# A change to a kernel

A Trainium2 kernel in raw Bass. Each change is traced through the code before it is run; then its result is given, and at the end why.

## The inputs

From the reference program:

~~~python
kernel_name = 'mk_cond_seq_d2_seqx_r4_0ed798'
~~~

The reference program's inputs, by name, type and shape:

~~~text
x: float32 [8, 512, 256]
itok_B_0_15: int32 [8]
itok_B_34_63: int32 [8]
fside_Bx16xSxS_0: float32 [8, 16, 512, 512]
mask_Bx1xSxS_bk0: bool [8, 1, 512, 512]
L0_cond_down_W: float32 [64, 256]
L0_cond_down_b: float32 [64]
L0_cond_up_W: float32 [256, 64]
L0_cond_up_b: float32 [256]
L0_cond_expert_W: float32 [16, 64, 64]
L0_cond_expert_b: float32 [16, 64]
L0_cond_domain_emb: float32 [16, 64]
L0_cond_ln_gamma: float32 [256]
L0_cond_ln_beta: float32 [256]
L1_cond_W_ada: float32 [256, 512]
L1_cond_b_ada: float32 [512]
L1_cond_Wq: float32 [256, 256]
L1_cond_bq: float32 [256]
L1_cond_Wk: float32 [256, 256]
L1_cond_bk: float32 [256]
L1_cond_Wv: float32 [256, 256]
L1_cond_bv: float32 [256]
L1_cond_Wo: float32 [256, 256]
L1_cond_bo: float32 [256]
L1_cond_W1: float32 [256, 1024]
L1_cond_b1: float32 [1024]
L1_cond_W2: float32 [1024, 256]
L1_cond_b2: float32 [256]
L1_cond_g2: float32 [256]
L1_cond_beta2: float32 [256]
~~~

## The kernel

This version passes the check below. Parts that the changes do not touch are left out, as marked.

~~~python
from contextlib import ExitStack
import numpy as np
import concourse.bass as bass
from concourse import mybir
F32 = mybir.dt.float32
BF16 = mybir.dt.bfloat16
I32 = mybir.dt.int32
U8 = mybir.dt.uint8
ALU = mybir.AluOpType
ACT = mybir.ActivationFunctionType
P = 128
B, S, D = 8, 512, 256
H, HD = 16, 16
A, E = 64, 16
F = 1024
EPS = 1e-5
CH = 256
NCH = B * S // CH
CT = D // P
FT = F // P
GH = 4
# ... lines 22 to 24 left out
KT = S // P
# ... lines 26 to 30 left out
K_SLOTS = 5
# ... lines 32 to 34 left out
PE_AT = dict(up=0.3, v=(1.0, 2.0), q=(8.6, 10.0), xt1=12.6, k=(15.6, 16.3), down=(24.3, 25.3),
             pv=(13.6, 21.6, 29.6, 5.6), spread=(22.3, 6.3))
# ... lines 37 to 39 left out
SP_AT = dict(tail=1.0, x=3.0, q=13.6, stack=(17.0, 19.0, 26.0), mask=12.0, mod=12.3, xt=27.0, k=19.6,
             keys=(20.3, 22.0, 27.0))
# ... lines 42 to 48 left out
VEC = {"bq": 0, "bk": 2, "g2": 4, "beta2": 6, "b1": 8, "down_b": 16, "freq": 17}
# ... lines 50 to 56 left out
    return dict(attn=0 <= i < NCH, prev=1 <= i <= NCH, nxt=0 <= i + 1 < NCH, pre=0 <= i + 2 < NCH,
                qv=0 <= i + 1 < NCH, down=i % 2 == 1 and 0 <= i + 3 < NCH)
# ... lines 59 to 84 left out
def wait(eng, sem, value):
    if value <= 0:
        return
    eng.wait_ge(sem, value)
# ... lines 89 to 105 left out
def build(nc, x, x_t, t_tok, e_tok, bias, mask, downT, upT, up_b, experts, gamma, beta,
# ... lines 107 to 114 left out
    q_d = dram("q_parts", (NCH, 2, 3, P, CH), BF16)
    k_d = dram("k_parts", (NCH, 2, K_SLOTS, P, CH), BF16)
# ... lines 117 to 119 left out
    with ExitStack() as ctx:
# ... lines 121 to 124 left out
        def sem(name):
            return ctx.enter_context(nc.semaphore(name))
        ident = sb("ident", [P, P])
        down_w = sb("down_w", [P, CT, A])
        fold = sb("fold", [A + 1, B, D])
        wq_s = sb("wq_s", [P, CT, D])
        wk_s = sb("wk_s", [P, CT, D])
        wv_s = sb("wv_s", [P, CT, D])
        wo_s = sb("wo_s", [P, CT, D])
# ... lines 134 to 139 left out
        b2_r = sb("b2_r", [P, D])
        vec = sb("vec", [P, 18])
        nbq = sb("nbq", [P, 2])
# ... lines 143 to 149 left out
        pT = [sb(f"pT{g}", [P, GH, KT, CH]) for g in range(2)]
# ... lines 151 to 153 left out
        xT1 = [sb(f"xT1{n}", [P, CT, CH]) for n in range(2)]
        h2 = sb("h2", [A + 1, S])
        mod = sb("mod", [P, 2 * D])
        xm = sb("xm", [P, 2, D])
        xs = sb("xs", [P, XR, 2, D])
        qb = sb("qb", [P, 3, 2 * CH], BF16)
        kb = [sb(f"kb{n}", [P, 3, 2 * CH], BF16) for n in range(2)]
# ... lines 161 to 182 left out
        tb = sb("tb", [P, B], BF16)
        tb2 = sb("tb2", [P, B], BF16)
        pt0 = pT[0][:, :, :, :].rearrange("p h k q -> p (h k q)")
        w_ada_s = pt0[:, 0:1024].rearrange("p (j n) -> p j n", j=2)
# ... lines 187 to 196 stand in the diff
        shift_w = spare[:, F + P:F + 3 * P].rearrange("p (c n) -> p c n", n=P)
        shift_c = spare[:, F + 3 * P:F + 3 * P + CT]
        sc = [ps("sc0"), ps("sc1")]
        tp = [ps("tp0"), ps("tp1")]
        pv = ps("pv")
        la, lb, lc = ps("la"), ps("lb"), ps("lc")
        def norm_bank(a):
            return sc[0] if a == 1 else la
        def q_bank(c):
            return tp[0] if c == 0 else lb
        def v_bank(c):
# ... lines 208 to 213 stand in the diff
            return hn if a == 1 else xm
        def w1_bank(f, p):
            banks = {NCH - 1: (lc, sc[0], sc[1], tp[0]), NCH - 2: (lc, lb, lc, lb), NCH - 3: (lc, lb, lc, lc)}
            return banks.get(f, (lc, lc, lc, lc))[p]
        def w1_fix_bank(half):
            return (lc, la)[half]
        def inverse_bank(ri):
            return sc[0] if ri == 2 * NCH - 1 else pv
        def tanh_of(f, p):
# ... lines 223 to 240 stand in the diff
            def load(sem_name, pairs):
                for dst, src in pairs:
                    sp.dma_start(dst, src).then_inc(s[sem_name], 16)
            def load_bias(n):
                wait(sp, s["pt_ready"], 2 * (n - NB) + 2)
                i, hh = n // H, n % H
                sp.dma_start(bias_s[:, n % NB, :, :], bias_v[(i // 2) * H + head_of(hh), i % 2]
                             ).then_inc(bias_in[n % NB], 16)
            def load_mask(i):
                wait(sp, s["mask_ready"], i)
                sp.dma_start(mask_raw[:, :, :], mask_v[i // 2, i % 2]).then_inc(s["mask_in"], 16)
            def store_queries(c):
                sp.wait_ge(s["d_q"], c + 1)
                for m in range(2):
                    sp.dma_start(q_d[c, m].rearrange("n p t -> p n t"), qb[:, :, m * CH:(m + 1) * CH]
                                 ).then_inc(s["q_out"], 16)
            def store_keys(c):
                sp.wait_ge(s["d_k"], c + 1)
                for m in range(2):
                    cols = slice(m * CH, (m + 1) * CH)
                    sp.dma_start(k_d[c, m, 0:3].rearrange("n p t -> p n t"), kb[c % 2][:, :, cols]
# ... lines 262 to 270 stand in the diff
                                 q_rows[i, g % 2, 0:n, GH * (g // 2):GH * (g // 2) + GH, :]).then_inc(stq_in[g], 16)
            def load_half_keys(b, g, e):
                wait(sp, s["sc_ready"], TI * (2 * b - 1) + TG * (g + 1))
                sp.wait_ge(k_out[g % 2], 32 * (2 * b + e + 1))
                for row, parts, k0 in RUNS:
                    n = parts * HD
                    sp.dma_start(stk[row:row + n, e, GH * g:GH * g + GH, :],
                                 k_rows[2 * b + e, g % 2, k0 * HD:k0 * HD + n, GH * (g // 2):GH * (g // 2) + GH, :]
                                 ).then_inc(stk_in[g], 16)
            def load_keys(b, g):
                load_half_keys(b, g, 0)
                load_half_keys(b, g, 1)
            def load_x(a):
                wait(sp, s["d_x1"], 1 if a == 2 else a if a > 2 else 0)
                if a == 1:
                    sp.dma_start(outb[:, :].rearrange("p (j n) -> p j n", j=2), x_v[a]).then_inc(s["x1_in"], 16)
                else:
                    sp.dma_start(xin[:, :, :], x_v[a]).then_inc(s["x_in"], 16)
            def load_xt(b):
# ... lines 290 to 296 stand in the diff
                load(done, [(ew_all[:, b, :], experts[bass.ds(e, 1)].rearrange("e a o -> (e a) o"))])
            load("vec_in", [(e_i[:, :], e_tok.to_broadcast([P, B])), (t_i[:, :], t_tok.to_broadcast([P, B])),
                            (vec[:, :], vecs), (ident[:, :], ident_in)])
            load("down_in", [(down_w[:, :, :], downT.rearrange("(c p) a -> p c a", p=P))])
            load_xt(0)
            load("up_in", [(up_w[0:A], upT), (up_w[A:A + 1], up_b)])
            sp.wait_ge(s["idx_ready"], 1)
            load_expert(0, "expert0_in")
# ... lines 305 to 339 stand in the diff
                a, c = i + 2, i + 1
                AT = SP_AT
                def steps(t, at):
                    n = H * i + int(t) // 2 + 5
# ... lines 344 to 365 left out
                    for f in range(max(0, i - 2), min(i, NCH)):
                        if at == ffn_at(f)["store"]:
                            sp.wait_ge(s["d_out"], f + 1)
                            sp.dma_start(out_v[f], outb[:, :].rearrange("p (j n) -> p j n", j=2)
                                         ).then_inc(s["out_out"], 16)
# ... lines 371 to 375 left out
        def _(pool):
            count = [0]
            def link(ins):
                count[0] += 1
                ins.then_inc(s["pool_chain"], 1)
                pool.wait_ge(s["pool_chain"], count[0])
# ... lines 382 to 384 left out
            def mask_head(i, hh):
                n = H * i + hh
                pool.wait_ge(bias_in[n % NB], 16 * (n // NB + 1))
                pool.wait_ge(s["mask_ready"], i + 1)
                tile = bias_s[:, n % NB, :, :]
                pool.tensor_tensor(tile, mask_f[:, :, :], tile, ALU.subtract).then_inc(s["masked"], 1)
            def convert_mask(i):
                pool.wait_ge(s["mask_in"], 16 * (i + 1))
                wait(pool, s["masked"], H * i)
                pool.tensor_scalar(mask_f[:, :, :], mask_raw[:, :, :], MASKED, 0.0, ALU.mult, ALU.add
                                   ).then_inc(s["mask_ready"], 1)
# ... lines 396 to 403 left out
            def inverse1(a):
                pool.wait_ge(s["d_mv1"], a + 1)
                wait(pool, s["d_xm"], a - 1)
                rsqrt(mv1[a % 2][:, :, 1], rs1[a % 2][:, :]).then_inc(s["g_rs1"], 1)
            def residual(a):
                pool.wait_ge(s["d_xm"], a + 1)
                wait(pool, s["d_x2"], a - XR + 1)
                if a == 0:
# ... lines 412 to 422 stand in the diff
                a, m = i + 2, i - 1
                AT = POOL_AT
                for hh in range(H + 1):
# ... lines 426 to 433 left out
                    if i > 0 and hh == (9 if i == NCH - 1 else AT["rs2"]):
                        pool.wait_ge(s["d_mv2"], m + 1)
                        wait(pool, s["d_hn"], m)
                        rsqrt(mv2[:, :, 1], rs2[:, :]).then_inc(s["g_rs2"], 1)
                        pool.wait_ge(s["a_x2"], m + 1)
                        pool.wait_ge(s["b2_in"], 16)
# ... lines 440 to 446 stand in the diff
        def _(pe):
            def transposes(dst, src, done):
                for ct in range(CT):
# ... lines 450 to 453 left out
            def adapter_down(b, ct):
                if ct == 0:
                    pe.wait_ge(s["xt_in"], 16 * (b + 1))
                    wait(pe, s["a_gelu"], b)
                last = pe.matmul(lc[0:A, :], down_w[:, ct, :], xT[:, ct, :], start=(ct == 0), stop=(ct == CT - 1))
                if ct == CT - 1:
                    last.then_inc(s["p_down"], 1)
# ... lines 461 to 467 left out
            def turn_rows(a):
                pe.wait_ge(s["d_xm"], a + 1)
# ... lines 470 to 475 left out
            def queries(c, mt):
                last = project(q_bank(c), wq_s, c, mt)
                if mt == 1:
                    last.then_inc(s["p_q"], 1)
            def keys(c, mt):
                last = project(k_bank(c), wk_s, c, mt)
                if mt == 1:
                    last.then_inc(s["p_k"], 1)
            def values(c, j):
                for ct in range(CT):
                    last = pe.matmul(v_bank(c)[:, j * D:(j + 1) * D], xT1[c % 2][:, ct, j * P:(j + 1) * P],
# ... lines 487 to 495 stand in the diff
                last.then_inc(s["emb_sum"], 1)
            def turn_experts(b0, b1, done):
# ... lines 498 to 503 stand in the diff
            pe.wait_ge(s["down_in"], 16)
            adapter_down(0, 0)
            adapter_down(0, 1)
            pe.wait_ge(s["eff0"], 1)
            turn_experts(0, 1, "turned0")
            pe.wait_ge(s["up_in"], 32)
            pe.wait_ge(s["spread0"], 1)
            fold_expert(0, tp[1], 0).then_inc(s["fold_sum"], 1)
# ... lines 512 to 548 stand in the diff
            def body(i, attn, prev, nxt, pre, qv, down):
                a, c = i + 2, i + 1
                AT = PE_AT
                def norm_steps(t):
                    if pre and t == AT["up"]:
                        wait(pe, s["a_xt1"], a)
                        wait(pe, s["d_out"], i - 2)
# ... lines 556 to 560 left out
                    if qv and t in AT["v"]:
                        if t == AT["v"][0]:
                            pe.wait_ge(s["a_xt1"], c + 1)
                            pe.wait_ge(s["d_k"], c + 1)
                            wait(pe, s["a_hT"], i - 1)
                        values(c, AT["v"].index(t))
                    if pre and t in AT["k"]:
                        if t == AT["k"][0]:
                            pe.wait_ge(s["a_xt1"], a + 1)
                            pe.wait_ge(s["d_q"], c + 1)
# ... lines 571 to 578 left out
                def shift_sums(half):
                    cols = slice(half * 512, (half + 1) * 512)
# ... lines 581 to 683 left out
                def score(t):
                    hh, j = t // 2, t % 2
# ... lines 686 to 698 left out
                if i == 1:
                    pe.wait_ge(s["wo_in"], 16)
# ... lines 701 to 709 left out
        def _(act):
            def adapter_gelu(b):
                act.wait_ge(s["p_down"], b + 1)
                wait(act, s["p_up"], 2 * b)
                act.activation(h2[0:A, :], lc[0:A, :], ACT.Gelu, bias=vec[0:A, VEC["down_b"]:VEC["down_b"] + 1]
                               ).then_inc(s["a_gelu"], 1)
            def copy_rows(a):
                act.wait_ge(s["p_xt1"], a + 1)
                wait(act, s["p_q"], a - 1)
                wait(act, s["p_k"], a - 1)
                act.copy(xT1[a % 2][:, :, :].rearrange("p c n -> p (c n)"), norm_bank(a)[:, :]
                         ).then_inc(s["a_xt1"], 1)
            def queries(c, part):
                if part == 0:
                    act.wait_ge(s["p_q"], c + 1)
                    wait(act, s["q_out"], 32 * c)
                    for mt in range(2):
                        cols = slice(mt * CH, (mt + 1) * CH)
                        last = act.activation(qb[:, 0, cols], q_bank(c)[:, cols], ACT.Identity, bias=nbq[:, mt:mt + 1])
                    last.then_inc(s["a_q0"], 1)
                else:
                    act.wait_ge(s["d_qr"], c + 1)
                    act.copy(qb[:, 1, :], q_bank(c)[:, :]).then_inc(s["a_q1"], 1)
            def keys(c, part):
                if part == 0:
                    act.wait_ge(s["p_k"], c + 1)
                    wait(act, k_out[0], 32 * (c - 1))
                    wait(act, k_out[1], 32 * (c - 1))
                    for mt in range(2):
                        cols = slice(mt * CH, (mt + 1) * CH)
                        last = act.activation(kb[c % 2][:, 0, cols], k_bank(c)[:, cols], ACT.Identity,
                                              bias=vec[:, VEC["bk"] + mt:VEC["bk"] + mt + 1])
                    last.then_inc(s["a_k0"], 1)
# ... lines 743 to 748 stand in the diff
            act.wait_ge(s["vec_in"], 64)
            load("norm_in", [(gamma_r[:, :], gamma.to_broadcast([P, D])), (beta_r[:, :], beta.to_broadcast([P, D]))])
            load("k_w_in", [(wk_s[:, :, :], wk.rearrange("(c p) n -> p c n", p=P))])
# ... lines 752 to 755 left out
            act.wait_ge(s["idx_ready"], 2)
            act.activation(sm[:, 12, :], sm[:, 11, :], ACT.Sin).then_inc(s["setup_act"], 1)
            act.wait_ge(s["setup_act"], 1)
            act.activation(sm[:, 13, :], sm[:, 12, :], ACT.Exp, scale=-1.0).then_inc(s["setup_act"], 1)
            act.wait_ge(s["turned"], 1)
            act.copy(ew_t[0:A, 1:B, 0:A], pv[0:A, A:B * A].rearrange("p (b o) -> p b o", o=A)).then_inc(s["spread"], 1)
            act.wait_ge(s["q_w_in"], 16)
            wqf = wq_s[:, :, :].rearrange("p c n -> p (c n)")
            act.activation(wqf, wqf, ACT.Identity, scale=-0.25).then_inc(s["scaled"], 1)
            act.wait_ge(s["fold_sum"], 2)
            act.copy(fold[:, 1, :], tp[1][0:A + 1, D:2 * D])
# ... lines 767 to 790 stand in the diff
                def norm_steps(t):
                    if qv and t in AT["q"]:
                        queries(c, AT["q"].index(t))
# ... lines 794 to 812 left out
                def mid_steps(m, at):
                    if at == mid_at(m)["copy"]:
                        act.wait_ge(s["d_mv2"], m + 1)
                        wait(act, s["d_out"], m - 1)
                        act.copy(x2s[m % 2][:, :], lb[:, :]).then_inc(s["a_x2"], 1)
                def steps(t, at):
                    norm_steps(t)
                    if i == 1 and t in W1_AT["scale"]:
                        ct = W1_AT["scale"].index(t)
                        act.wait_ge(s["p_w1_sums"], 2)
                        act.activation(w1_s[:, ct, :], w1_s[:, ct, :], ACT.Identity,
                                       scale=vec[:, VEC["g2"] + ct:VEC["g2"] + ct + 1]).then_inc(s["a_w1_scaled"], 1)
# ... lines 825 to 840 left out
                def soften(t):
                    hh, j = t // 2, t % 2
# ... lines 843 to 859 left out
        def _(dve):
# ... lines 861 to 866 left out
            def su(ins):
                step("setup_chain", ins)
                after("setup_chain")
            ef, ec, ok, bad = (sm[:, k, 0:B] for k in range(4))
            def indices():
# ... lines 872 to 874 left out
                dve.tensor_tensor(ok, ef, ec, ALU.is_equal).then_inc(s["idx_ready"], 1)
                dve.wait_ge(s["idx_ready"], 1)
                su(dve.tensor_scalar(bad, ok, -1.0, 1.0, ALU.mult, ALU.add))
            def angles():
                tf, q0, hi, lo, r, q1 = (sm[:, k, 0:B] for k in range(4, 10))
# ... lines 880 to 889 left out
            def turns_of_angles():
                q1, arg, turns = sm[:, 9, 0:B], sm[:, 10, :], sm[:, 14, :]
                freq = vec[:, VEC["freq"]:VEC["freq"] + 1]
                for j in range(2):
                    su(dve.tensor_scalar(arg[:, j * B:(j + 1) * B], q1, freq, None, ALU.mult))
                    su(dve.tensor_scalar(turns[:, j * B:(j + 1) * B], arg[:, j * B:(j + 1) * B],
                                         float(1 / TWO_PI), 0.25 * j, ALU.mult, ALU.add))
                su(dve.tensor_scalar(turns, turns, MAGIC, None, ALU.add))
                su(dve.tensor_scalar(turns, turns, MAGIC, None, ALU.subtract))
                for part in (C1, C2, C3):
                    su(dve.scalar_tensor_tensor(out=arg, in0=turns, scalar=-part, in1=arg, op0=ALU.mult, op1=ALU.add))
                su(dve.tensor_scalar(arg[:, B:2 * B], arg[:, B:2 * B], float(np.pi / 2), None, ALU.add))
                dve.tensor_scalar(sm[:, 11, :], arg, -PI_IN, PI_IN, ALU.max, ALU.min).then_inc(s["idx_ready"], 1)
            def gate_embedding():
# ... lines 904 to 910 stand in the diff
                badb = bad[0:A, b0:b1].unsqueeze(2).to_broadcast([A, n, A])
                su(dve.tensor_tensor(ew_all[:, b0:b1, 0:A + 1], ew_all[:, b0:b1, 0:A + 1], okb, ALU.mult))
                su(dve.tensor_tensor(ew_fin[:, b0:b1, :], ident[0:A, 0:A].unsqueeze(1).to_broadcast([A, n, A]),
                                     badb, ALU.mult))
                su(dve.tensor_tensor(ew_t[0:A, b0:b1, A], ew_all[:, b0:b1, A], ew_all[:, b0:b1, A + 1], ALU.add))
                dve.tensor_tensor(ew_fin[:, b0:b1, :], ew_fin[:, b0:b1, :], ew_all[:, b0:b1, 0:A], ALU.add
# ... lines 917 to 924 stand in the diff
                                     ALU.subtract))
                for ct in range(CT):
                    su(dve.tensor_scalar(shift_w[:, ct, :], ones, shift_c[:, ct:ct + 1], None, ALU.mult))
# ... lines 928 to 938 left out
            def scaled(bank, dst, scalar, op0, other, op1):
# ... lines 940 to 943 left out
            def add_residual(a):
                dve.wait_ge(s["p_up"], a + 1)
                if a == 1:
                    dve.wait_ge(s["x1_in"], 16)
                else:
                    dve.wait_ge(s["x_in"], 16 * max(a, 1))
                dve.tensor_tensor(norm_bank(a)[:, :], norm_bank(a)[:, :], rows_in(a), ALU.add).then_inc(s["d_x1"], 1)
# ... lines 951 to 955 left out
            def center(a):
                bank = norm_bank(a)
# ... lines 958 to 962 left out
            def normalize(a):
                bank = norm_bank(a)
# ... lines 965 to 969 left out
                row_stats("pre_chain", norm_bank(a), st[a % 2])
            def second_mean(a):
                mean_var("pre_chain", st[a % 2], mv1[a % 2], "d_mv1")
# ... lines 973 to 979 stand in the diff
                dve.wait_ge(s["g_rs1"], a + 1)
                after("pre_chain")
                if a > 1:
                    dve.wait_ge(s["p_xt1"], a)
                    dve.wait_ge(s["g_xs"], a)
                dst = rows_out(a)
                scaled(norm_bank(a), lambda j: dst[:, j, :], lambda j: rs1[a % 2][:, j:j + 1],
                       ALU.mult, mod[:, D:2 * D], ALU.add).then_inc(s["d_xm"], 1)
            def query_parts(c, part):
                bank = q_bank(c)
                if part == 0:
                    dve.wait_ge(s["a_q0"], c + 1)
                    for mt in range(2):
                        cols = slice(mt * CH, (mt + 1) * CH)
                        last = dve.scalar_tensor_tensor(out=bank[:, cols], in0=bank[:, cols], scalar=nbq[:, mt:mt + 1],
                                                        in1=qb[:, 0, cols], op0=ALU.add, op1=ALU.subtract)
                    last.then_inc(s["d_qr"], 1)
                else:
                    dve.wait_ge(s["a_q1"], c + 1)
                    dve.tensor_tensor(qb[:, 2, :], bank[:, :], qb[:, 1, :], ALU.subtract).then_inc(s["d_q"], 1)
            def key_parts(c, part):
                bank, b = k_bank(c), kb[c % 2]
                if part == 0:
                    dve.wait_ge(s["a_k0"], c + 1)
                    for mt in range(2):
                        cols = slice(mt * CH, (mt + 1) * CH)
                        last = dve.scalar_tensor_tensor(out=bank[:, cols], in0=bank[:, cols],
                                                        scalar=vec[:, VEC["bk"] + mt:VEC["bk"] + mt + 1],
                                                        in1=b[:, 0, cols], op0=ALU.add, op1=ALU.subtract)
                    last.then_inc(s["d_kr"], 1)
# ... lines 1010 to 1015 stand in the diff
                wait(dve, s["pv_done"], 2 * NG * (b - 1))
                if c == 0:
                    dve.wait_ge(s["pool_chain"], 3)
                dst = v_all[b % 2][:, 2 * (c % 2):2 * (c % 2) + 2, HD:].rearrange("p j (h e) -> p j h e", e=2 * HD)
                dve.tensor_tensor(dst[:, :, :, 0:HD],
                                  v_bank(c)[:, :].rearrange("p (j h d) -> p j h d", j=2, d=HD),
                                  bv_r[:, :].rearrange("p (h d) -> p h d", d=HD).unsqueeze(1).to_broadcast(
                                      [P, 2, H, HD]), ALU.add).then_inc(s["d_v"], 1)
            su(dve.memset(h2[A:A + 1, :], 1.0))
            su(dve.memset(ew_t[A:A + 1, :, 0:A], 0.0))
            su(dve.memset(ew_t[A:A + 1, :, A:A + 1], 1.0))
# ... lines 1027 to 1068 stand in the diff
            for ft in range(FT):
                ins = dve.tensor_scalar(b1_diag[:, ft, :], ident[:, :], vec[:, VEC["b1"] + ft:VEC["b1"] + ft + 1],
                                        None, ALU.mult)
            ins.then_inc(s["w1_parts"], 1)
            def body(i, attn, prev, nxt, pre, qv, down):
# ... lines 1074 to 1120 left out
                def w1_steps(t):
                    if t in W1_AT["lift"]:
                        half = W1_AT["lift"].index(t)
                        cols = slice(half * 512, (half + 1) * 512)
# ... lines 1125 to 1243 left out
~~~

## The check

Each version is built for the chip and then run in the instruction-level simulator with its race detector on. The run must end, and the outputs must be finite and agree with the reference within bounds. A version can fail by a data race, a semaphore race, a deadlock, NaN or inf, wrong values, a read of memory that it has not written, or a refusal by the build. The simulator fills memory that was never written with NaN and refuses most reads of bytes that still belong to an earlier tile.

## Change 1, to the kernel above

~~~diff
--- before.py
+++ after.py
@@ -187,10 +187,11 @@
         ew_all = pt0[0:A, 1024:1024 + B * (A + 2)].rearrange("p (b o) -> p b o", b=B)
         ew_fin = pt0[0:A, 1600:1600 + B * A].rearrange("p (b o) -> p b o", b=B)
         ew_t = pt0[0:A + 1, 2144:2144 + B * (A + 1)].rearrange("p (b o) -> p b o", b=B)
-        ada_r = pt0[0:B, 2688:3200]
+        ada_r = pt0[:, 2688:3200]
         emb_s = pt0[0:B, 3200:3712]
         sm = pt0[:, 3712:3968].rearrange("p (k n) -> p k n", n=2 * B)
         up_w = pT[1][0:A + 1, 0, 0, :]
+        emb0 = pT[1][:, 0, 1, :].rearrange("p (j n) -> p j n", j=2)
         spare = act_s[:, :, :].rearrange("p f n -> p (f n)")
         b1_diag = spare[:, 0:F].rearrange("p (f n) -> p f n", n=P)
         ones = spare[:, F:F + P]
@@ -208,6 +209,9 @@
             return tp[1] if c == 0 else lb
         def k_bank(c):
             return sc[1] if c == 1 else lb
+        def early_bank(what, m):
+            return {("k0", 0): lb, ("k1", 0): sc[1], ("q0", 0): tp[0],
+                    ("k0", 1): la, ("k1", 1): sc[0], ("q0", 1): pv}[what, m]
         def rows_in(a):
             return outb[:, :] if a == 1 else xin[:, :, :].rearrange("p j n -> p (j n)")
         def rows_out(a):
@@ -223,18 +227,19 @@
             return mask_f[:, p % 2, :] if f == NCH - 1 else th[:, :]
         names = """
             vec_in down_in ada_in up_in norm_in k_w_in q_w_in v_w_in b2_in wo_in ffn_w_in expert0_in experts_in
-            idx_ready setup_act setup_chain eff0 eff silu_ready emb_sum emb_ready emb_out turned0 turned spread0
+            idx_ready setup_act setup_chain eff0 eff emb_sum emb_ready emb_out turned0 turned spread0
             spread fold_sum folded scaled w1_parts p_w1_sums a_w1_scaled d_w1 mask_in mask_ready masked
             sc_ready smax probs pt_ready copied_v copied_a pv_done x_in x1_in xt_in p_down
             a_gelu p_up d_x1 d_mv0 g_rs0 mod_in d_mv1 g_rs1 d_xm p_xt1 a_xt1 p_q p_k a_q0 a_q1 a_k0 a_k1
             d_qr d_kr d_q d_k p_v d_v g_xs q_out pre_chain mid_chain pool_chain
             d_recip a_wide p_rin a_rin d_ctx p_wo d_x2 a_x2 d_mv2 g_rs2 d_hn p_ht a_hT g_x2 p_w1 a_th d_act
-            p_w2 d_out out_out""".split()
+            p_w2 d_out out_out eff_parts emb0_ready emb0_sum half_p half_hi half_rest half_mid half_lo""".split()
         s = {n: sem(n) for n in names}
         bias_in = [sem(f"bias_in{n}") for n in range(NB)]
         stq_in = [sem(f"stq_in{g}") for g in range(NG)]
         stk_in = [sem(f"stk_in{g}") for g in range(NG)]
         k_out = [sem(f"k_out{m}") for m in range(2)]
+        q0_out = sem("q0_out")
         block = ctx.enter_context(nc.Block())
         @block.sync
         def _(sp):
@@ -262,9 +267,19 @@
                                  ).then_inc(k_out[m], 16)
                     sp.dma_start(k_d[c, m, 3:5].rearrange("n p t -> p n t"), kb[c % 2][:, 0:2, cols]
                                  ).then_inc(k_out[m], 16)
+            def store_early_keys(c, m):
+                if m == 0:
+                    sp.wait_ge(s["half_lo"], c + 1)
+                else:
+                    sp.wait_ge(s["d_k"], c + 1)
+                cols = slice(m * CH, (m + 1) * CH)
+                sp.dma_start(k_d[c, m, 0:3].rearrange("n p t -> p n t"), kb[c][:, :, cols]).then_inc(k_out[m], 16)
+                sp.dma_start(k_d[c, m, 3:5].rearrange("n p t -> p n t"), kb[c][:, 0:2, cols]).then_inc(k_out[m], 16)
             def load_queries(i, g):
                 wait(sp, s["sc_ready"], TI * (i - 1) + TG * (g + 1))
                 sp.wait_ge(s["q_out"], 32 * (i + 1))
+                if i == 0:
+                    sp.wait_ge(q0_out, 16)
                 for row, parts, _ in RUNS:
                     n = parts * HD
                     sp.dma_start(stq[row:row + n, GH * g:GH * g + GH, :],
@@ -290,7 +305,8 @@
                 wait(sp, s["p_down"], b)
                 sp.dma_start(xT[:, :, :], xt_v[b]).then_inc(s["xt_in"], 16)
             def load_mod(b):
-                wait(sp, s["d_xm"], 2 * b)
+                sp.wait_ge(s["emb_out"], 16)
+                sp.wait_ge(s["d_xm"], 2 * b)
                 sp.dma_start(mod[:, :], emb_d[b:b + 1].to_broadcast([P, 2 * D])).then_inc(s["mod_in"], 16)
             def load_expert(b, done):
                 e = sp.value_load(idx_i[0:1, b:b + 1], min_val=0, max_val=E - 1)
@@ -305,35 +321,33 @@
             load_x(0)
             load_x(1)
             load("ada_in", [(w_ada_s, w_ada.rearrange("(c p) n -> p c n", p=P)),
-                            (ada_r, b_ada.to_broadcast([B, 2 * D]))])
+                            (ada_r, b_ada.to_broadcast([P, 2 * D]))])
             for b in range(1, B):
                 load_expert(b, "experts_in")
             load_xt(1)
+            load_mask(0)
+            for n in range(4):
+                load_bias(n)
             sp.wait_ge(s["emb_ready"], 1)
             load("emb_out", [(emb_d, emb_s)])
-            sp.wait_ge(s["emb_out"], 16)
-            load_mod(0)
-            load("b2_in", [(b2_r[:, :], b2.to_broadcast([P, D]))])
-            load_mask(0)
-            load_bias(0)
-            load_bias(1)
-            store_keys(0)
+            store_early_keys(0, 0)
+            store_early_keys(1, 0)
             load_half_keys(0, 0, 0)
-            store_keys(1)
             load_half_keys(0, 0, 1)
             load_x(2)
-            load_bias(2)
+            store_early_keys(0, 1)
+            store_early_keys(1, 1)
+            load_keys(0, 1)
             load_queries(0, 1)
-            load_keys(0, 1)
             load_mod(1)
-            load_bias(3)
-            load_queries(0, 2)
-            load_keys(0, 2)
             load_bias(4)
             load_bias(5)
-            load("wo_in", [(wo_s[:, :, :], wo.rearrange("(c p) n -> p c n", p=P))])
+            load_keys(0, 2)
+            load_queries(0, 2)
+            load("b2_in", [(b2_r[:, :], b2.to_broadcast([P, D]))])
             load_bias(6)
             load_bias(7)
+            load("wo_in", [(wo_s[:, :, :], wo.rearrange("(c p) n -> p c n", p=P))])
             load("ffn_w_in", [(w1_s[:, :, :], w1.rearrange("(c p) n -> p c n", p=P)),
                              (w2_s[:, :, :], w2.rearrange("(c p) n -> p c n", p=P))])
             def body(i, attn, prev, nxt, pre, qv, down):
@@ -412,11 +426,28 @@
                     pool.wait_ge(s["v_w_in"], 48)
                 pool.tensor_tensor(xs[:, a % XR, :, :], rows_out(a)[:, :, :],
                                    bo_r[:, :].unsqueeze(1).to_broadcast([P, 2, D]), ALU.add).then_inc(s["g_xs"], 1)
+            ok, bad = sm[:, 2, 0:B], sm[:, 3, 0:B]
+            def effective(b0, b1):
+                n = b1 - b0
+                okb = ok[0:A, b0:b1].unsqueeze(2).to_broadcast([A, n, A + 1])
+                badb = bad[0:A, b0:b1].unsqueeze(2).to_broadcast([A, n, A])
+                pool.wait_ge(s["experts_in"], 16 * n)
+                pool.wait_ge(s["eff0"], 1)
+                link(pool.tensor_tensor(ew_all[:, b0:b1, 0:A + 1], ew_all[:, b0:b1, 0:A + 1], okb, ALU.mult))
+                link(pool.tensor_tensor(ew_fin[:, b0:b1, :], ident[0:A, 0:A].unsqueeze(1).to_broadcast([A, n, A]),
+                                        badb, ALU.mult))
+                pool.tensor_tensor(ew_t[0:A, b0:b1, A], ew_all[:, b0:b1, A], ew_all[:, b0:b1, A + 1], ALU.add
+                                   ).then_inc(s["eff"], 1)
+                pool.tensor_tensor(ew_fin[:, b0:b1, :], ew_fin[:, b0:b1, :], ew_all[:, b0:b1, 0:A], ALU.add
+                                   ).then_inc(s["eff"], 1)
             inverse0(0)
             inverse0(1)
+            effective(1, B)
+            convert_mask(0)
             inverse1(0)
             inverse1(1)
-            convert_mask(0)
+            mask_head(0, 0)
+            mask_head(0, 1)
             residual(0)
             residual(1)
             def body(i, attn, prev, nxt, pre, qv, down):
@@ -440,7 +471,7 @@
                         rows = x2s[m % 2][:, :].rearrange("p (j n) -> p j n", j=2)
                         pool.tensor_tensor(rows, rows, b2_r[:, :].unsqueeze(1).to_broadcast([P, 2, D]), ALU.add
                                            ).then_inc(s["g_x2"], 1)
-                    if attn and hh < H:
+                    if attn and hh < H and H * i + hh > 1:
                         mask_head(i, hh)
             each_iteration(body)
         @block.tensor
@@ -487,9 +518,15 @@
                                      wv_s[:, ct, :], start=(ct == 0), stop=(ct == CT - 1))
                 if j == 1:
                     last.then_inc(s["p_v"], 1)
+            def first_embedding():
+                pe.wait_ge(s["ada_in"], 32)
+                pe.wait_ge(s["emb0_ready"], 1)
+                for j in range(2):
+                    last = pe.matmul(lb[:, :], emb0[:, j, :], w_ada_s[:, j, :], start=(j == 0), stop=(j == 1))
+                last.then_inc(s["emb0_sum"], 1)
             def embedding():
                 pe.wait_ge(s["ada_in"], 32)
-                pe.wait_ge(s["silu_ready"], 1)
+                pe.wait_ge(s["emb0_ready"], 1)
                 for j in range(2):
                     last = pe.matmul(tp[0][0:B, :], sm[:, 15, j * B:(j + 1) * B], w_ada_s[:, j, :],
                                      start=(j == 0), stop=(j == 1))
@@ -498,6 +535,24 @@
                 for b in range(b0, b1):
                     last = pe.transpose(pv[0:A, b * A:(b + 1) * A], ew_fin[:, b, :], ident[0:A, 0:A])
                 last.then_inc(s[done], 1)
+            def early_parts(m):
+                for what, w, c in (("k0", wk_s, 0), ("k1", wk_s, 1), ("q0", wq_s, 0)):
+                    if m == 0 and what == "k0":
+                        pe.wait_ge(s["k_w_in"], 16)
+                        pe.wait_ge(s["a_xt1"], 1)
+                        pe.wait_ge(s["folded"], 2)
+                    if m == 0 and what == "k1":
+                        pe.wait_ge(s["a_xt1"], 2)
+                    if m == 0 and what == "q0":
+                        pe.wait_ge(s["scaled"], 1)
+                        pe.wait_ge(s["emb_ready"], 1)
+                    for ct in range(CT):
+                        last = pe.matmul(early_bank(what, m)[:, 0:CH], w[:, ct, m * P:(m + 1) * P],
+                                         xT1[c][:, ct, :], start=(ct == 0), stop=(ct == CT - 1))
+                    if m == 0:
+                        last.then_inc(s["half_p"], 1)
+                    else:
+                        last.then_inc(s["p_q" if what == "q0" else "p_k"], 1)
             def fold_expert(b, bank, j):
                 return pe.matmul(bank[0:A + 1, j * D:(j + 1) * D], ew_t[:, b, :], up_w, start=True, stop=True)
             pe.wait_ge(s["vec_in"], 64)
@@ -512,37 +567,29 @@
             pe.wait_ge(s["folded"], 1)
             adapter_up(0)
             adapter_up(1)
-            pe.wait_ge(s["eff"], 1)
+            first_embedding()
+            embedding()
+            pe.wait_ge(s["eff"], 2)
             turn_experts(1, B, "turned")
-            embedding()
             pe.wait_ge(s["spread"], 1)
             fold_expert(1, tp[1], 1)
             for b in range(2, 4):
                 fold_expert(b, sc[1], b % 2)
+            pe.wait_ge(s["mod_in"], 1)
             for b in range(4, 6):
                 fold_expert(b, lb, b % 2)
             for b in range(6, 8):
                 last = fold_expert(b, lc, b % 2)
             last.then_inc(s["fold_sum"], 1)
-            pe.wait_ge(s["folded"], 2)
-            adapter_down(1, 0)
-            adapter_down(1, 1)
             turn_rows(0)
             turn_rows(1)
-            pe.wait_ge(s["k_w_in"], 16)
-            pe.wait_ge(s["a_xt1"], 1)
-            keys(0, 0)
-            keys(0, 1)
-            pe.wait_ge(s["a_xt1"], 2)
-            keys(1, 0)
-            keys(1, 1)
-            pe.wait_ge(s["scaled"], 1)
-            pe.wait_ge(s["emb_ready"], 1)
-            queries(0, 0)
-            queries(0, 1)
+            early_parts(0)
+            early_parts(1)
             pe.wait_ge(s["v_w_in"], 48)
             values(0, 0)
             values(0, 1)
+            adapter_down(1, 0)
+            adapter_down(1, 1)
             pe.wait_ge(s["d_k"], 2)
             pe.wait_ge(s["d_q"], 1)
             pe.wait_ge(s["d_v"], 1)
@@ -743,6 +790,30 @@
                 else:
                     act.wait_ge(s["d_kr"], c + 1)
                     act.copy(kb[c % 2][:, 1, :], k_bank(c)[:, :]).then_inc(s["a_k1"], 1)
+            def early_part(what, m, part):
+                bank = early_bank(what, m)[:, 0:CH]
+                dst = (qb if what == "q0" else kb[int(what[1])])[:, part, m * CH:(m + 1) * CH]
+                u = ("k0", "k1", "q0").index(what) + 1
+                if part == 0:
+                    bias = nbq[:, m:m + 1] if what == "q0" else vec[:, VEC["bk"] + m:VEC["bk"] + m + 1]
+                    if m == 0:
+                        act.wait_ge(s["half_p"], u)
+                        act.activation(dst, bank, ACT.Identity, bias=bias).then_inc(s["half_hi"], 1)
+                    elif what == "q0":
+                        act.wait_ge(s["p_q"], 1)
+                        act.activation(dst, bank, ACT.Identity, bias=bias).then_inc(s["a_q0"], 1)
+                    else:
+                        act.wait_ge(s["p_k"], u)
+                        act.activation(dst, bank, ACT.Identity, bias=bias).then_inc(s["a_k0"], 1)
+                elif m == 0:
+                    act.wait_ge(s["half_rest"], u)
+                    act.copy(dst, bank).then_inc(s["half_mid"], 1)
+                elif what == "q0":
+                    act.wait_ge(s["d_qr"], 1)
+                    act.copy(dst, bank).then_inc(s["a_q1"], 1)
+                else:
+                    act.wait_ge(s["d_kr"], u)
+                    act.copy(dst, bank).then_inc(s["a_k1"], 1)
             def load(sem_name, pairs):
                 for dst, src in pairs:
                     act.dma_start(dst, src).then_inc(s[sem_name], 16)
@@ -767,24 +838,31 @@
             act.copy(fold[:, 2:4, :].rearrange("p b d -> p (b d)"), sc[1][0:A + 1, :])
             act.copy(fold[:, 4:6, :].rearrange("p b d -> p (b d)"), lb[0:A + 1, :])
             act.copy(fold[:, 6:8, :].rearrange("p b d -> p (b d)"), lc[0:A + 1, :]).then_inc(s["folded"], 1)
-            adapter_gelu(1)
-            act.activation(sm[:, 13, :], sm[:, 12, :], ACT.Exp, scale=-1.0)
             copy_rows(0)
             copy_rows(1)
-            keys(0, 0)
-            keys(0, 1)
-            keys(1, 0)
-            queries(0, 0)
-            keys(1, 1)
-            queries(0, 1)
+            early_part("k0", 0, 0)
+            early_part("k1", 0, 0)
+            early_part("k0", 0, 1)
+            early_part("q0", 0, 0)
+            early_part("k1", 0, 1)
+            early_part("k0", 1, 0)
+            early_part("q0", 0, 1)
+            early_part("k1", 1, 0)
+            early_part("k0", 1, 1)
+            act.wait_ge(s["half_lo"], 3)
+            act.dma_start(q_d[0, 0].rearrange("n p t -> p n t"), qb[:, :, 0:CH]).then_inc(q0_out, 16)
+            early_part("q0", 1, 0)
+            early_part("k1", 1, 1)
+            early_part("q0", 1, 1)
             act.wait_ge(s["d_q"], 1)
-            for m in range(2):
-                act.dma_start(q_d[0, m].rearrange("n p t -> p n t"), qb[:, :, m * CH:(m + 1) * CH]
-                              ).then_inc(s["q_out"], 16)
-            act.wait_ge(s["q_out"], 32)
+            for n in (slice(0, 2), slice(2, 3)):
+                act.dma_start(q_d[0, 1, n].rearrange("n p t -> p n t"), qb[:, n, CH:2 * CH]).then_inc(s["q_out"], 16)
+            act.wait_ge(q0_out, 16)
             for row, parts, _ in RUNS:
                 act.dma_start(stq[row:row + parts * HD, 0:GH, :], q_rows[0, 0, 0:parts * HD, 0:GH, :]
                               ).then_inc(stq_in[0], 16)
+            adapter_gelu(1)
+            act.activation(sm[:, 13, :], sm[:, 12, :], ACT.Exp, scale=-1.0)
             def body(i, attn, prev, nxt, pre, qv, down):
                 a, c = i + 2, i + 1
                 AT = ACT_AT
@@ -904,7 +982,11 @@
                 dve.wait_ge(s["setup_act"], 2)
                 su(dve.tensor_scalar(sm[:, 14, :], sm[:, 13, :], 1.0, None, ALU.add))
                 su(dve.reciprocal(sm[:, 14, :], sm[:, 14, :]))
-                dve.tensor_tensor(sm[:, 15, :], sm[:, 12, :], sm[:, 14, :], ALU.mult).then_inc(s["silu_ready"], 1)
+                su(dve.tensor_tensor(sm[:, 15, :], sm[:, 12, :], sm[:, 14, :], ALU.mult))
+                for j in range(2):
+                    last = dve.tensor_scalar(emb0[:, j, :], ident[:, :], 0.0, sm[:, 15, j * B:j * B + 1],
+                                             ALU.mult, ALU.add)
+                last.then_inc(s["emb0_ready"], 1)
             def effective(b0, b1, done):
                 n = b1 - b0
                 okb = ok[0:A, b0:b1].unsqueeze(2).to_broadcast([A, n, A + 1])
@@ -917,8 +999,16 @@
                                   ).then_inc(s[done], 1)
             def modulation():
                 dve.wait_ge(s["emb_sum"], 1)
-                su(dve.tensor_tensor(emb_s, tp[0][0:B, :], ada_r, ALU.add))
-                dve.tensor_scalar(emb_s[:, 0:D], emb_s[:, 0:D], 1.0, None, ALU.add).then_inc(s["emb_ready"], 1)
+                dve.scalar_tensor_tensor(out=emb_s[:, 0:D], in0=tp[0][0:B, 0:D], scalar=1.0, in1=ada_r[0:B, 0:D],
+                                         op0=ALU.add, op1=ALU.add)
+                dve.tensor_tensor(emb_s[:, D:2 * D], tp[0][0:B, D:2 * D], ada_r[0:B, D:2 * D], ALU.add
+                                  ).then_inc(s["emb_ready"], 1)
+            def first_modulation():
+                dve.wait_ge(s["emb0_sum"], 1)
+                dve.wait_ge(s["ada_in"], 32)
+                dve.scalar_tensor_tensor(out=mod[:, 0:D], in0=lb[:, 0:D], scalar=1.0, in1=ada_r[:, 0:D],
+                                         op0=ALU.add, op1=ALU.add)
+                dve.tensor_tensor(mod[:, D:2 * D], lb[:, D:2 * D], ada_r[:, D:2 * D], ALU.add).then_inc(s["mod_in"], 1)
             def shift_parts():
                 su(dve.memset(ones, 1.0))
                 su(dve.tensor_tensor(shift_c, vec[:, VEC["beta2"]:VEC["beta2"] + CT], vec[:, VEC["g2"]:VEC["g2"] + CT],
@@ -973,7 +1063,7 @@
             def modulate(a):
                 bank = norm_bank(a)
                 dve.wait_ge(s["d_mv1"], a + 1)
-                dve.wait_ge(s["mod_in"], 16 * (a // 2 + 1))
+                dve.wait_ge(s["mod_in"], 16 * (a // 2) + 1)
                 step("pre_chain", scaled(bank, lambda j: bank[:, j * D:(j + 1) * D], lambda j: mv1[a % 2][:, j, 0:1],
                                          ALU.subtract, mod[:, 0:D], ALU.mult))
             def shift(a):
@@ -1010,6 +1100,30 @@
                 else:
                     dve.wait_ge(s["a_k1"], c + 1)
                     dve.tensor_tensor(b[:, 2, :], bank[:, :], b[:, 1, :], ALU.subtract).then_inc(s["d_k"], 1)
+            def early_rest(what, m):
+                bank, u = early_bank(what, m)[:, 0:CH], ("k0", "k1", "q0").index(what) + 1
+                hi = (qb if what == "q0" else kb[int(what[1])])[:, 0, m * CH:(m + 1) * CH]
+                bias = nbq[:, m:m + 1] if what == "q0" else vec[:, VEC["bk"] + m:VEC["bk"] + m + 1]
+                if m == 0:
+                    dve.wait_ge(s["half_hi"], u)
+                elif what == "q0":
+                    dve.wait_ge(s["a_q0"], 1)
+                else:
+                    dve.wait_ge(s["a_k0"], u)
+                last = dve.scalar_tensor_tensor(out=bank, in0=bank, scalar=bias, in1=hi, op0=ALU.add,
+                                                op1=ALU.subtract)
+                last.then_inc(s["half_rest" if m == 0 else "d_qr" if what == "q0" else "d_kr"], 1)
+            def early_low(what, m):
+                bank, u = early_bank(what, m)[:, 0:CH], ("k0", "k1", "q0").index(what) + 1
+                b, cols = qb if what == "q0" else kb[int(what[1])], slice(m * CH, (m + 1) * CH)
+                if m == 0:
+                    dve.wait_ge(s["half_mid"], u)
+                elif what == "q0":
+                    dve.wait_ge(s["a_q1"], 1)
+                else:
+                    dve.wait_ge(s["a_k1"], u)
+                dve.tensor_tensor(b[:, 2, cols], bank, b[:, 1, cols], ALU.subtract
+                                  ).then_inc(s["half_lo" if m == 0 else "d_q" if what == "q0" else "d_k"], 1)
             def values(c):
                 b = c // 2
                 dve.wait_ge(s["p_v"], c + 1)
@@ -1027,42 +1141,47 @@
             dve.wait_ge(s["vec_in"], 64)
             indices()
             angles()
+            turns_of_angles()
+            su(dve.tensor_scalar(nbq[:, :], vec[:, 0:2], -0.25, None, ALU.mult))
             dve.wait_ge(s["expert0_in"], 16)
             effective(0, 1, "eff0")
-            turns_of_angles()
             dve.wait_ge(s["turned0"], 1)
             dve.tensor_copy(ew_t[0:A, 0, 0:A], pv[0:A, 0:A]).then_inc(s["spread0"], 1)
-            su(dve.tensor_scalar(nbq[:, :], vec[:, 0:2], -0.25, None, ALU.mult))
             dve.wait_ge(s["fold_sum"], 1)
             dve.tensor_copy(fold[:, 0, :], tp[1][0:A + 1, 0:D]).then_inc(s["folded"], 1)
+            gate_embedding()
             add_residual(0)
-            add_residual(1)
-            gate_embedding()
             first_stats(0)
             first_mean(0)
+            add_residual(1)
             first_stats(1)
             first_mean(1)
-            dve.wait_ge(s["experts_in"], 16 * (B - 1))
-            effective(1, B, "eff")
             center(0)
             center(1)
-            modulation()
             normalize(0)
             normalize(1)
             second_stats(0)
             second_mean(0)
+            first_modulation()
             second_stats(1)
             second_mean(1)
             modulate(0)
             modulate(1)
             shift(0)
             shift(1)
-            key_parts(0, 0)
-            key_parts(0, 1)
-            key_parts(1, 0)
-            query_parts(0, 0)
-            key_parts(1, 1)
-            query_parts(0, 1)
+            modulation()
+            early_rest("k0", 0)
+            early_rest("k1", 0)
+            early_low("k0", 0)
+            early_rest("q0", 0)
+            early_low("k1", 0)
+            early_rest("k0", 1)
+            early_low("q0", 0)
+            early_rest("k1", 1)
+            early_low("k0", 1)
+            early_rest("q0", 1)
+            early_low("k1", 1)
+            early_low("q0", 1)
             dve.wait_ge(s["v_w_in"], 48)
             values(0)
             shift_parts()
~~~

### Trace

**Step 1, the hunks in order.**
- `ada_r` grows to 128 partitions. New `emb0` in `pT[1][:,0,1,:]`.
- `early_bank`: lb, sc1, tp0, la, sc0, pv.
- Semaphore list: `silu_ready` goes; `eff_parts`, `emb0_*`, `half_*` and `q0_out` arrive.
- SP: `store_early_keys`, a `q0_out` wait, `load_mod` waits on `emb_out`, a reordered prologue.
- Pool: `effective(1, B)`, two early `mask_head` calls, a skip in the body.
- PE: `first_embedding`, `early_parts`, a new order.
- ACT: `early_part`, split query stores, `adapter_gelu(1)` later.
- DVE: `emb0` fill, `first_modulation`, `early_rest`, `early_low`, a new order; the `mod_in` wait becomes `16 * (a // 2) + 1`.

**Step 2, aliases.** In `pt0`: `w_ada_s` 0–1024, `ew_all` to 1552, `ew_fin` 1600–2112, `ew_t` 2144–2664, `ada_r` 2688–3200, `emb_s` to 3712, `sm` to 3968. The wider `ada_r` overlaps none of them. In `pT[1]`, `up_w` is row k=0 and `emb0` is row k=1, 2×128 = 256 columns. These are disjoint.

**Step 3, first embedding.** `emb0` is `ident*0 + sm[:,15,j*B]`, so every column holds batch 0's value. `sm` row 15 was written under `su`, which waits. The matmul writes 128×512 fp32 into lb, one full bank. `ident` is covered by `vec_in` 64, `w_ada_s` by `ada_in` 32. `first_modulation` reads one PSUM and one SBUF tensor, as VectorE allows. Its second write increments `mod_in` to 1, and `modulate(0)` waits for 1, closing the same-engine read-after-write. PE waits `mod_in` 1 before the folds of experts 4 and 5 reuse lb.

**Step 4, `mod_in` with mixed increments.** DVE adds 1, then `load_mod(1)` adds 16; a=2 and a=3 wait for 17, the last pair (b=7) for 113. Can DMA increments meet PE's wait for 1? `load_mod(1)` stands behind `store_early_keys(0,1)`, which waits `d_k`, which follows PE's `p_k`, after PE's wait. The order is fixed. The Trainium skill (DMA: Bandwidth & Descriptors) asks for a dedicated semaphore that is 0 at first DMA use; here it is 1. The arithmetic holds, since 17 is reached only with all 16. Some risk of a builder rule remains.

**Step 5, experts on Pool.** `experts_in` is 16·7 = 112, matching n=7. `ok` and `bad` are ordered by `eff0`. The first two ops are linked; both adds read linked results. `eff` reaches 2 and PE waits 2. ACT's spread copy writes columns 0:A of `ew_t`, Pool writes column A: different bytes. All operands are in SBUF. DVE's `pool_chain >= 3` counts links whose early ones are in left-out lines; the two new links follow `inverse0`, so no earlier count moves.

**Step 6, is there a startup cycle?** Pool `convert_mask(0)` now precedes `inverse1`; its mask load sits before SP's `emb_ready` wait, behind `load_xt(1)`, which needs `p_down` 1. Biases 0 to 3 are issued there too. DVE `modulation` comes after `shift(1)`, needing `g_rs1`, which needs none of SP's later work. PE's `eff` wait needs Pool after `inverse0`, which needs DVE's `first_mean`, which needs `p_up` 2, already issued. PE's `mod_in` wait needs `emb0_sum`, issued earlier, and DVE statistics. ACT waits `turned`, then `fold_sum`, in PE's order. No cycle is found.

**Step 7, banks of the early parts.** m=0: lb and sc1 are free by `folded` 2, tp0 by `emb_ready`. m=1: la and sc0 are free because `a_xt1` 1 and 2 were waited, and pv because `spread` was waited. Six distinct banks, so PE never writes one being read. Within a bank ACT and DVE alternate: `half_hi`, `half_rest`, `half_mid`, `half_lo`. Before the body PE waits `d_k` 2 and `d_q` 1, releasing la, sc0 and pv. `values(0)` uses tp1, free by `folded` 2.

**Step 8, run of the counts.** For m=0 ACT goes k0, k1, q0 in both parts, DVE the same in rest and low: each counter reads 1, 2, 3. For m=1 `a_k0` and `d_kr` are 1, 2 for k0, k1. ACT's `half_lo` 3 wait comes after `early_part("k0",1,1)`; DVE's low q0 m=0 needs `half_mid` 3, already given. DVE's `early_rest("q0", 1)` needs `a_q0`, which ACT issues right after that wait. Final `p_k` 2, `p_q` 1, `d_k` 2, `d_q` 1 match the later code.

**Step 9, query stores.** m=0 goes under `q0_out` 16, m=1 as two DMAs under `q_out`, 32 in all. ACT's load reads `q_rows[0, 0]`, only m=0, and waits `q0_out`. SP waits for both. ACT's `queries(1)` waits `q_out` 32 and has already waited `q0_out`, so `qb` is safe.

**Step 10, key stores.** `store_early_keys(0,0)` and `(1,0)` put 64 on `k_out[0]`, and `load_half_keys(0,0,0)` waits 32. Can chunk 1's increments fill the count? On the chip they can: the skill's DMA page describes two transfers in flight sharing one semaphore. Before the change, `k_out[1]` already had this shape: `store_keys(0)` and `store_keys(1)` both add 32, no `k_out[1]` wait stands between them, and `load_keys(0, 1)` first waits 32. That version passed, so the check evidently accepts the shape on one issuing queue. The hazard is real for silicon and stays a moderate risk.

**Step 11, the removed `emb_out` wait.** SP no longer waits right after its store until `emb_s` has been read. It overlies `pT[0]` head 3, k 0 to 2. `load_mod(1)` waits `emb_out` before `load_bias(4)`, so head 4's mask, and whatever waits for it, is ordered. PE's first `pv` slot at 13.6 suggests that head 3's transposes trail head 4's scores. The deciding lines are left out.

**Step 12, remaining moves.** `adapter_down(1)` uses lc after `folded` 2; `adapter_gelu(1)` waits `p_down` 2, issued before PE's body waits. `mask_head` is skipped for exactly n=0 and 1. `load_mod(1)` overwrites `mod` only after `d_xm` 2. `b2_in` is still waited on Pool. The two halves of `emb_s` are disjoint and in-order, with the increment on the second.

**Step 13, weighing.** No certain fault appears. The riskiest new access is the read of chunk 0's keys behind `k_out[0] >= 32`, closed for this check by the `k_out[1]` precedent; next come the `emb_s` reuse and the mixed `mod_in`. The forecast is a pass, with a race as the likeliest alternative.

Verdict before the run: it passes the check (chance of passing: 74 in 100).

### Result

The version failed with a semaphore race.

~~~text
SemaphoreRace: SP (I-193) waits for semaphore $218 k_out0 >= 32, which can be met by SP (I-187) (incremented it to 16), SP (I-188) (incremented it to 32) and also by SP (I-190) (incremented it to 48), SP (I-191) (incremented it to 64): on hardware the wait may pass after either.
~~~

## Trying a fix

Step 10 found this: I-187 and I-188 are `store_early_keys(0, 0)`, I-190 and I-191 `store_early_keys(1, 0)`, and I-193 waits for 32 on `k_out0`. Each chunk's wait must precede the next chunk's stores; `k_out[1]` has the same slip and gets the same order.

~~~diff
--- before.py
+++ after.py
@@ -332,11 +332,12 @@
             load("emb_out", [(emb_d, emb_s)])
             store_early_keys(0, 0)
+            load_half_keys(0, 0, 0)
             store_early_keys(1, 0)
-            load_half_keys(0, 0, 0)
             load_half_keys(0, 0, 1)
             load_x(2)
             store_early_keys(0, 1)
+            load_half_keys(0, 1, 0)
             store_early_keys(1, 1)
-            load_keys(0, 1)
+            load_half_keys(0, 1, 1)
             load_queries(0, 1)
             load_mod(1)
~~~

SP now passes the wait for 32 before it issues chunk 1's two stores, so 48 and 64 come after the wait on either semaphore. The same DMAs and counts remain. The added blocking is on stores already issued, so no cycle should arise, provided the group 1 `sc_ready` wait is likely not positive for batch 0. The remaining risk is a hidden second fault, in the mixed `mod_in` or the reuse of `emb_s`. Chance of passing: 80 in 100.

The patched version passed the check.

The run confirms that the new order closes the race; it does not test the `k_out[1]` hunk alone, and the patched version was not run on a chip. The patch cures the fault but gives up having both chunks' stores in flight together. "Each chunk's wait must precede the next chunk's stores" is too strong: a semaphore per chunk would also do. The forecast's `sc_ready` remark guesses at left-out lines, as it admits.

## Why change 1 failed

An increment that a wait did not count is safe when it is ordered after that wait, or after the increments that the wait counted. The message shows the first half of the rule broken, and the Trainium skill's page on DMA gives the ground for the second: completion is not FIFO per issuing engine. Before the change, `load_half_keys(0, 0, 0)` stood between `store_keys(0)` and `store_keys(1)`. On a chip the load could read key rows of `k_d` before they land, giving possibly stale data (not run).

The trace in hindsight. Step 10 had the right suspicion and closed it on "the check evidently accepts the shape on one issuing queue". That was inferred from `k_out[1]` in the passing kernel, without comparing what stood between the statements.

There, `load_half_keys(0, 0, 0)` and `load_half_keys(0, 0, 1)` waited on `k_out[0]` before `load_keys(0, 1)`. Why the check let the first wait on `k_out[1]` through is not settled by the printed text. The second of those waits needs chunk 1's m=0 stores, issued after chunk 0's m=1 stores, and may bring some order with it. In the failing version no such wait stood before the one that failed, so the two cases are not alike.

For `k_out[0]` the diff itself showed the loss: the old order store, load, store, load became store, store, load, load. Step 13 then relied on the same precedent.

The mixed increments of `mod_in` in step 4 and the `emb_s` reuse in step 11 are unchanged in the patched version, which passed. Neither made the check fail.

To carry over. When a change moves a second DMA ahead of the wait for the first on a shared semaphore, count every increment that can land before that wait passes. A total above the awaited value can be a race unless the extra increments are ordered after the counted ones. One issuing queue does not give that order, and a similar-looking pair in the passing code does not excuse it.
